# A change to a kernel

A Trainium2 kernel in raw Bass. Each change is traced through the code before it is run; then its result is given, and at the end why.

## The inputs

From the reference program:

~~~python
kernel_name = 'mk_flamingo_gated_d1_seqx_r8_8cf8cb'
~~~

The reference program's inputs, by name, type and shape:

~~~text
x: float32 [32, 64, 512]
ctx_1024: float32 [32, 64, 128]
g_xattn: float32 [1]
g_ffn: float32 [1]
L0_xattn_Wq: float32 [64, 64]
L0_xattn_Wk: float32 [64, 64]
L0_xattn_Wv: float32 [64, 64]
L0_xattn_Wskip: float32 [64, 64]
L0_ffn_kernel: bool [512, 512]
L0_ffn_scale: float32 []
~~~

## The kernel

This version passes the check below.

~~~python
from contextlib import ExitStack
import concourse.bass as bass
from concourse import mybir
F32 = mybir.dt.float32
F16 = mybir.dt.float16
U8 = mybir.dt.uint8
ALU = mybir.AluOpType
ACT = mybir.ActivationFunctionType
AX_X = mybir.AxisListType.X
P = 128
EPS = 1e-5
def live(count):
    return not isinstance(count, int) or count > 0
def flamingo_gated_block(nc, x, ctx, g_xattn, g_ffn, Wq, Wk, Wv, Wskip, signs, scale, out):
    B, C, N = x.shape
    M = ctx.shape[2]
    PAIRS = B * C // P
    NT = N // P
    assert 2 * C == P and M == P and N == 4 * P and PAIRS % 2 == 0 and PAIRS >= 8
    x_pairs = x.rearrange("(t b) c n -> (b c) t n", b=2)
    ctx_pairs = ctx.rearrange("(t b) c m -> (b c) t m", b=2)
    out_pairs = out.rearrange("(t b) c n -> (b c) t n", b=2)
    halves = [slice(0, C), slice(C, 2 * C)]
    with ExitStack() as stack:
        def sbuf(name, shape, dtype=F32):
            return stack.enter_context(nc.sbuf_tensor(name, shape, dtype))
        def bank(name, shape):
            return stack.enter_context(nc.psum_tensor(name, shape, F32))
        def sem(name):
            return stack.enter_context(nc.semaphore(name))
        ident = sbuf("ident", [P, P])
        minus_half = sbuf("minus_half", [P, 2])
        wq_sb = sbuf("wq_sb", [C, C])
        wk_sb = sbuf("wk_sb", [C, C])
        wskip_twice = sbuf("wskip_twice", [C, 2, C])
        wv_twice = sbuf("wv_twice", [C, 2, C])
        gates = sbuf("gates", [P, 4])
        tanh_gates = sbuf("tanh_gates", [P, 2])
        ffn_gain = sbuf("ffn_gain", [P, 1])
        signs_raw = sbuf("signs_raw", [P, NT, N], U8)
        signs_sb = sbuf("signs_sb", [P, NT, N], F16)
        score_w = sbuf("score_w", [P, P])
        skip_w = sbuf("skip_w", [P, P])
        value_w = sbuf("value_w", [P, P])
        x_all = sbuf("x_all", [P, PAIRS, N])
        ctx_in = sbuf("ctx_in", [P, 2, M])
        keys_values = sbuf("keys_values", [P, 2, 2, P])
        up = sbuf("up", [P, 2, N])
        x1 = sbuf("x1", [P, 2, N])
        minus_max = sbuf("minus_max", [P, 2, NT])
        sums = sbuf("sums", [P, 2, NT])
        inv_sums = sbuf("inv_sums", [P, 2, NT])
        probs = sbuf("probs", [P, 2, 2, NT, M])
        probs_t = sbuf("probs_t", [P, 2, N])
        moments = sbuf("moments", [P, 2, 6])
        mean_var = sbuf("mean_var", [P, 2, 2])
        var_eps = sbuf("var_eps", [P, 2])
        minus_mean = sbuf("minus_mean", [P, 2])
        rstd = sbuf("rstd", [P, 2])
        shift = sbuf("shift", [P, 2])
        x1_normed = sbuf("x1_normed", [P, NT, P])
        turned_hi = sbuf("turned_hi", [P, NT, P], F16)
        turned_lo = sbuf("turned_lo", [P, NT, P], F16)
        ps_scores = [bank(f"ps_scores{b}", [P, NT, M]) for b in range(2)]
        ps_probs_t = [bank(f"ps_probs_t{b}", [P, N]) for b in range(2)]
        ps_attn = bank("ps_attn", [P, N])
        ps_turned = bank("ps_turned", [P, NT, P])
        ps_ffn = bank("ps_ffn", [P, N])
        ps_kv = bank("ps_kv", [P, 4, P])
        w_loaded = sem("w_loaded")
        gates_loaded = sem("gates_loaded")
        signs_loaded = sem("signs_loaded")
        x_loaded = [sem(f"x_loaded{k}") for k in range(2)]
        ctx_loaded = [sem(f"ctx_loaded{k}") for k in range(2)]
        stored = sem("stored")
        consts_set = sem("consts_set")
        ident_ready = sem("ident_ready")
        tanh_ready = sem("tanh_ready")
        gain_ready = sem("gain_ready")
        w_products = sem("w_products")
        w_ready = sem("w_ready")
        signs_ready = sem("signs_ready")
        kv_made = sem("kv_made")
        attn_made = sem("attn_made")
        ffn_made = sem("ffn_made")
        x1_turned = sem("x1_turned")
        kv_ready = sem("kv_ready")
        up_ready = sem("up_ready")
        hi_ready = sem("hi_ready")
        probs_t0_ready = sem("probs_t0_ready")
        probs_t1_ready = sem("probs_t1_ready")
        lo_ready = sem("lo_ready")
        x_measured = sem("x_measured")
        x1_ready = sem("x1_ready")
        x1_measured = sem("x1_measured")
        out_ready = sem("out_ready")
        x1_normed_ready = sem("x1_normed_ready")
        scores_made = sem("scores_made")
        max_ready = sem("max_ready")
        exp_ready = sem("exp_ready")
        inv_ready = sem("inv_ready")
        probs_ready = sem("probs_ready")
        probs_turned = sem("probs_turned")
        aggregated = sem("aggregated")
        stats_ready = sem("stats_ready")
        rstd_made = sem("rstd_made")
        norm_ready = sem("norm_ready")
        moments_seen = sem("moments_seen")
        norm_seen = sem("norm_seen")
        block = stack.enter_context(nc.Block())
        def norms_in(t):
            if isinstance(t, int):
                return slice(0 if t + 2 < PAIRS else 1, 2 if t >= 1 else 1)
            return slice(0, 2)
        @block.sync
        def _(sp):
            def load(t, par):
                if live(t - 1):
                    sp.wait_ge(x_measured, t - 1)
                sp.dma_start(x_all[:, t, :], x_pairs[:, t, :]).then_inc(x_loaded[par], 16)
                if live(t - 1):
                    sp.wait_ge(kv_made, t - 1)
                sp.dma_start(ctx_in[:, par, :], ctx_pairs[:, t, :]).then_inc(ctx_loaded[par], 16)
            def store(t):
                sp.wait_ge(out_ready, t + 1)
                sp.dma_start(out_pairs[:, t, :], x_all[:, t, :]).then_inc(stored, 16)
            load(0, 0)
            sp.dma_start(wk_sb[:, :], Wk).then_inc(w_loaded, 16)
            sp.dma_start(wq_sb[:, :], Wq).then_inc(w_loaded, 16)
            load(1, 1)
            for b in range(2):
                sp.dma_start(wv_twice[:, b, :], Wv).then_inc(w_loaded, 16)
                sp.dma_start(wskip_twice[:, b, :], Wskip).then_inc(w_loaded, 16)
            sp.dma_start(signs_raw[:, :, :], signs.rearrange("(k p) f -> p k f", p=P)).then_inc(signs_loaded, 16)
            LAG = 7
            for t in range(2, LAG):
                load(t, t % 2)
            with sp.Fori(LAG, PAIRS - 2, 2) as t:
                for odd in range(2):
                    load(t + odd, (LAG + odd) % 2)
                    store(t + odd - LAG)
            for t in range(PAIRS - 1, PAIRS):
                load(t, t % 2)
            for t in range(PAIRS - 1 - LAG, PAIRS):
                store(t)
            sp.wait_ge(stored, 16 * PAIRS)
        @block.tensor
        def _(pe):
            def kv(t, par):
                pe.wait_ge(ctx_loaded[par], 16 * (t // 2 + 1) if isinstance(t, int) else (t - par) * 8 + 16)
                if live(t):
                    pe.wait_ge(kv_ready, t)
                pe.matmul(ps_kv[:, 0, :], score_w[:, :], ctx_in[:, par, :], start=True, stop=True)
                pe.matmul(ps_kv[:, 1, :], ctx_in[:, par, :], value_w[:, :], start=True, stop=True).then_inc(kv_made, 1)
            def scores(t, par):
                pe.wait_ge(up_ready, t + 1)
                pe.wait_ge(kv_ready, t + 1)
                if live(t):
                    pe.wait_ge(exp_ready, 2 * t)
                for j in range(NT):
                    for b, half in enumerate(halves):
                        mm = pe.matmul(ps_scores[b][:, j, :], up[half, par, j * P:(j + 1) * P],
                                       keys_values[half, par, 0, :], start=True, stop=True)
                mm.then_inc(scores_made, 1)
            def values(t, par):
                pe.wait_ge(probs_t0_ready, t + 1)
                pe.wait_ge(probs_t1_ready, t + 1)
                for b, half in enumerate(halves):
                    mm = pe.matmul(ps_attn[half, :], keys_values[:, par, 1, half], probs_t[:, b, :],
                                   start=False, stop=True, skip_group_check=True)
                mm.then_inc(attn_made, 1)
            def ffn(t):
                pe.wait_ge(hi_ready, t + 1)
                pe.wait_ge(lo_ready, t + 1)
                if live(t):
                    pe.wait_ge(out_ready, t)
                for part in (turned_hi, turned_lo):
                    for k in range(NT):
                        mm = pe.matmul(ps_ffn[:, :], part[:, k, :], signs_sb[:, k, :],
                                       start=part is turned_hi and k == 0, stop=part is turned_lo and k == NT - 1)
                mm.then_inc(ffn_made, 1)
            def skip(t, par):
                if live(t):
                    pe.wait_ge(x1_ready, t)
                pe.matmul(ps_attn[:, :], skip_w[:, :], up[:, par, :], start=True, stop=False, skip_group_check=True)
            def turn_probs(t, par):
                for b in range(2):
                    pe.wait_ge(probs_ready, 2 * t + b + 1)
                    for j in range(NT):
                        mm = pe.transpose(ps_probs_t[b][:, j * P:(j + 1) * P], probs[:, par, b, j, :], ident[:, :])
                    mm.then_inc(probs_turned, 1)
            def turn_x1(t):
                pe.wait_ge(x1_normed_ready, t + 1)
                for k in range(NT):
                    mm = pe.transpose(ps_turned[:, k, :], x1_normed[:, k, :], ident[:, :])
                mm.then_inc(x1_turned, 1)
            def step(t, par, peeled=True):
                if not peeled or 0 <= t < PAIRS:
                    scores(t, par)
                if not peeled or t + 1 < PAIRS:
                    kv(t + 1, 1 - par)
                if not peeled or 2 <= t <= PAIRS + 1:
                    turn_x1(t - 2)
                if not peeled or 1 <= t <= PAIRS:
                    turn_probs(t - 1, 1 - par)
                    skip(t - 1, 1 - par)
                    values(t - 1, 1 - par)
                if not peeled or 2 <= t <= PAIRS + 1:
                    ffn(t - 2)
            pe.wait_ge(w_loaded, 16 * 6)
            for b, half in enumerate(halves):
                pe.matmul(ps_scores[0][half, 0, half], wk_sb[:, :], wq_sb[:, :], start=True, stop=True)
            pe.wait_ge(ident_ready, 2)
            pe.transpose(ps_scores[0][:, 1, 0:C], wskip_twice[:, :, :].rearrange("o b c -> o (b c)"), ident[0:C, 0:C])
            pe.transpose(ps_scores[0][:, 2, 0:C], wv_twice[:, :, :].rearrange("o b c -> o (b c)"),
                         ident[0:C, 0:C]).then_inc(w_products, 1)
            pe.wait_ge(w_ready, 1)
            kv(0, 0)
            for t in range(0, 2):
                step(t, t % 2)
            pe.wait_ge(signs_ready, 1)
            step(2, 0)
            with pe.Fori(3, PAIRS - 2, 2) as t:
                for odd in range(2):
                    step(t + odd, (1 + odd) % 2, peeled=False)
            for t in range(PAIRS - 1, PAIRS + 2):
                step(t, t % 2)
        @block.scalar
        def _(act):
            def head(t):
                act.wait_ge(x1_turned, t + 1)
                if live(t):
                    act.wait_ge(ffn_made, t)
                nc.scalar.activation(turned_hi[:, :, :], ps_turned[:, :, :], ACT.Copy).then_inc(hi_ready, 1)
            def exponentials(t, b, par):
                act.wait_ge(max_ready, 2 * t + b + 1)
                for j in range(NT):
                    last = nc.scalar.activation(probs[:, par, b, j, :], ps_scores[b][:, j, :], ACT.Exp,
                                                bias=minus_max[:, b, j:j + 1], accum_out=sums[:, b, j:j + 1])
                last.then_inc(exp_ready, 1)
            def copy_kv(t, par):
                act.wait_ge(kv_made, t + 1)
                if live(t - 1):
                    act.wait_ge(attn_made, t - 1)
                nc.scalar.activation(keys_values[:, par, :, :], ps_kv[:, 0:2, :], ACT.Copy).then_inc(kv_ready, 1)
            def normalize(t, par):
                act.wait_ge(norm_ready, t + 1)
                nc.scalar.activation(up[:, par, :], x_all[:, t, :], ACT.Identity, bias=shift[:, 0:1],
                                     scale=rstd[:, 0:1]).then_inc(up_ready, 1)
            def copy_probs(t):
                act.wait_ge(probs_turned, 2 * t + 1)
                if live(t):
                    act.wait_ge(attn_made, t)
                nc.scalar.activation(probs_t[:, 0, :], ps_probs_t[0][:, :], ACT.Copy).then_inc(probs_t0_ready, 1)
            def step(t, par, peeled=True):
                now = not peeled or 0 <= t < PAIRS
                if now:
                    exponentials(t, 0, par)
                if not peeled or 2 <= t <= PAIRS + 1:
                    head(t - 2)
                if not peeled or 1 <= t <= PAIRS:
                    copy_probs(t - 1)
                if now:
                    exponentials(t, 1, par)
                if not peeled or t + 1 < PAIRS:
                    copy_kv(t + 1, 1 - par)
                    normalize(t + 1, 1 - par)
            act.dma_start(gates[:, 0:1], g_xattn[None, :].broadcast_to([P, 1])).then_inc(gates_loaded, 16)
            act.dma_start(gates[:, 1:2], g_ffn[None, :].broadcast_to([P, 1])).then_inc(gates_loaded, 16)
            act.dma_start(gates[:, 2:3], scale[None, :].broadcast_to([P, 1])).then_inc(gates_loaded, 16)
            act.wait_ge(gates_loaded, 48)
            nc.scalar.activation(tanh_gates[:, :], gates[:, 0:2], ACT.Tanh).then_inc(tanh_ready, 1)
            for t in range(-1, 3):
                step(t, t % 2)
            with act.Fori(3, PAIRS - 2, 2) as t:
                for odd in range(2):
                    step(t + odd, (1 + odd) % 2, peeled=False)
            for t in range(PAIRS - 1, PAIRS + 2):
                step(t, t % 2)
        @block.vector
        def _(dve):
            def rest(t):
                dve.wait_ge(hi_ready, t + 1)
                nc.vector.tensor_tensor(turned_lo[:, :, :], ps_turned[:, :, :], turned_hi[:, :, :],
                                        ALU.subtract).then_inc(lo_ready, 1)
            def maxima(t, b):
                dve.wait_ge(scores_made, t + 1)
                nc.vector.tensor_reduce(minus_max[:, b, :], ps_scores[b][:, :, :], AX_X, ALU.max,
                                        negate=True).then_inc(max_ready, 1)
            def measure_x(t, par):
                dve.wait_ge(x_loaded[par], 16 * (t // 2 + 1) if isinstance(t, int) else (t - par) * 8 + 16)
                nc.vector.bn_stats(moments[:, 0, :], x_all[:, t, :]).then_inc(x_measured, 1)
            def residual(t, par):
                dve.wait_ge(attn_made, t + 1)
                nc.vector.tensor_tensor(x1[:, par, :], ps_attn[:, :], x_all[:, t, :], ALU.add).then_inc(x1_ready, 1)
                dve.wait_ge(x1_ready, t + 1)
                nc.vector.bn_stats(moments[:, 1, :], x1[:, par, :]).then_inc(x1_measured, 1)
            def statistics(t):
                cols = norms_in(t)
                if cols.start == 0:
                    dve.wait_ge(x_measured, t + 3)
                if cols.stop == 2:
                    dve.wait_ge(x1_measured, t)
                if live(t + 2):
                    dve.wait_ge(norm_ready, t + 2)
                dve.sem_inc(moments_seen, 1)
                if cols.start == 0:
                    last = nc.vector.bn_aggr(mean_var[:, 0, :], moments[:, 0, :])
                if cols.stop == 2:
                    last = nc.vector.bn_aggr(mean_var[:, 1, :], moments[:, 1, :])
                last.then_inc(aggregated, 1)
                dve.wait_ge(aggregated, t + 3)
                nc.vector.tensor_scalar(minus_mean[:, cols], mean_var[:, cols, 0], -1.0, None, ALU.mult)
                nc.vector.tensor_scalar(var_eps[:, cols], mean_var[:, cols, 1], EPS, None,
                                        ALU.add).then_inc(stats_ready, 1)
            def invert(t, b):
                if live(2 * t + b - 1):
                    dve.wait_ge(probs_ready, 2 * t + b - 1)
                dve.wait_ge(exp_ready, 2 * t + b + 1)
                nc.vector.reciprocal(inv_sums[:, b, :], sums[:, b, :]).then_inc(inv_ready, 1)
            def result(t, par):
                dve.wait_ge(ffn_made, t + 1)
                nc.vector.scalar_tensor_tensor(out=x_all[:, t, :], in0=ps_ffn[:, :], scalar=ffn_gain[:, 0:1],
                                               in1=x1[:, par, :], op0=ALU.mult, op1=ALU.add).then_inc(out_ready, 1)
            def copy_probs(t):
                dve.wait_ge(probs_turned, 2 * t + 2)
                if live(t):
                    dve.wait_ge(attn_made, t)
                nc.vector.tensor_copy(probs_t[:, 1, :], ps_probs_t[1][:, :]).then_inc(probs_t1_ready, 1)
            def step(t, par, peeled=True):
                now = not peeled or 0 <= t < PAIRS
                before = not peeled or 1 <= t <= PAIRS
                if not peeled or t >= 3:
                    result(t - 3, 1 - par)
                if now:
                    maxima(t, 0)
                    maxima(t, 1)
                if not peeled or t + 2 < PAIRS:
                    measure_x(t + 2, par)
                if now:
                    invert(t, 0)
                if before:
                    copy_probs(t - 1)
                if not peeled or 2 <= t <= PAIRS + 1:
                    rest(t - 2)
                if now:
                    invert(t, 1)
                if before:
                    residual(t - 1, 1 - par)
                if not peeled or t <= PAIRS:
                    statistics(t)
            nc.vector.memset(minus_half[:, :], -0.5).then_inc(consts_set, 1)
            for w in (score_w, skip_w, value_w):
                nc.vector.memset(w[:, :], 0.0).then_inc(consts_set, 1)
            step(-2, 0)
            dve.wait_ge(tanh_ready, 1)
            nc.vector.tensor_tensor(ffn_gain[:, :], tanh_gates[:, 1:2], gates[:, 2:3], ALU.mult).then_inc(gain_ready, 1)
            dve.wait_ge(w_products, 1)
            dve.wait_ge(consts_set, 4)
            for half in halves:
                nc.vector.tensor_scalar(score_w[half, half], ps_scores[0][half, 0, half], float(C) ** -0.5, None,
                                        ALU.mult)
                nc.vector.tensor_scalar(skip_w[half, half], ps_scores[0][half, 1, 0:C], tanh_gates[half, 0:1], None,
                                        ALU.mult)
                last = nc.vector.tensor_scalar(value_w[half, half], ps_scores[0][half, 2, 0:C],
                                               tanh_gates[half, 0:1], None, ALU.mult)
            last.then_inc(w_ready, 1)
            dve.wait_ge(gain_ready, 1)
            for t in range(-1, 3):
                step(t, t % 2)
            with dve.Fori(3, PAIRS - 4, 2) as t:
                for odd in range(2):
                    step(t + odd, (1 + odd) % 2, peeled=False)
            for t in range(PAIRS - 3, PAIRS + 3):
                step(t, t % 2)
        @block.gpsimd
        def _(pool):
            def norm_factors(t):
                cols = norms_in(t)
                pool.wait_ge(stats_ready, t + 3)
                if live(t + 2) and (not isinstance(t, int) or t + 1 < PAIRS):
                    pool.wait_ge(up_ready, t + 2)
                nc.gpsimd.tensor_tensor(rstd[:, cols], var_eps[:, cols], minus_half[:, cols],
                                        ALU.pow).then_inc(rstd_made, 1)
                pool.wait_ge(rstd_made, t + 3)
                nc.gpsimd.tensor_tensor(shift[:, cols], minus_mean[:, cols], rstd[:, cols],
                                        ALU.mult).then_inc(norm_ready, 1)
            def normalize_x1(t, par):
                pool.wait_ge(norm_ready, t + 4)
                if live(t):
                    pool.wait_ge(x1_turned, t)
                pool.sem_inc(norm_seen, 1)
                nc.gpsimd.tensor_scalar(x1_normed[:, :, :].rearrange("p k n -> p (k n)"), x1[:, par, :],
                                        rstd[:, 1:2], shift[:, 1:2], ALU.mult, ALU.add).then_inc(x1_normed_ready, 1)
            def divide(t, b, par):
                pool.wait_ge(inv_ready, 2 * t + b + 1)
                nc.gpsimd.tensor_tensor(probs[:, par, b, :, :], probs[:, par, b, :, :],
                                        inv_sums[:, b, :, None].broadcast_to([P, NT, M]),
                                        ALU.mult).then_inc(probs_ready, 1)
            def step(t, par, peeled=True):
                now = not peeled or 0 <= t < PAIRS
                if now:
                    divide(t, 0, par)
                if not peeled or t <= PAIRS:
                    norm_factors(t)
                if not peeled or 1 <= t <= PAIRS:
                    normalize_x1(t - 1, 1 - par)
                if now:
                    divide(t, 1, par)
            nc.gpsimd.memset(ident[:, :], 0.0).then_inc(ident_ready, 1)
            pool.wait_ge(ident_ready, 1)
            nc.gpsimd.affine_select(out=ident[:, :], in_=ident[:, :], compare_op=ALU.not_equal, fill=1.0, base=0,
                                    pattern=[[-1, P]], channel_multiplier=1).then_inc(ident_ready, 1)
            pool.wait_ge(consts_set, 1)
            step(-2, 0)
            pool.wait_ge(signs_loaded, 16)
            for k in range(NT):
                last = nc.gpsimd.tensor_scalar(signs_sb[:, k, :], signs_raw[:, k, :], 2.0, -1.0, ALU.mult, ALU.add)
            last.then_inc(signs_ready, 1)
            for t in range(-1, 3):
                step(t, t % 2)
            with pool.Fori(3, PAIRS - 4, 2) as t:
                for odd in range(2):
                    step(t + odd, (1 + odd) % 2, peeled=False)
            for t in range(PAIRS - 3, PAIRS + 2):
                step(t, t % 2)
_INS = ["x", "ctx_1024", "g_xattn", "g_ffn", "L0_xattn_Wq", "L0_xattn_Wk", "L0_xattn_Wv", "L0_xattn_Wskip",
        "L0_ffn_kernel", "L0_ffn_scale"]
def kernel(**inputs):
    import numpy as np
    import concourse.bacc as bacc
    from concourse.bass_utils import run_bass_kernel_spmd as run
    nc = bacc.Bacc("TRN2", target_bir_lowering=False, num_devices=1)
    arrays, args = {}, []
    for name in _INS:
        a = np.ascontiguousarray(inputs[name])
        arrays[f"in_{name}"] = a
        args.append(nc.dram_tensor(f"in_{name}", a.shape, mybir.dt.from_np(a.dtype), kind="ExternalInput").ap())
    shape = inputs["x"].shape
    args.append(nc.dram_tensor("out", shape, F32, kind="ExternalOutput").ap())
    flamingo_gated_block(nc, *args)
    return run(nc, [arrays], core_ids=[0]).results[0]["out"]
~~~

## The check

Each version is built for the chip and then run in the instruction-level simulator with its race detector on. The run must end, and the outputs must be finite and agree with the reference within bounds. A version can fail by a data race, a semaphore race, a deadlock, NaN or inf, wrong values, a read of memory that it has not written, or a refusal by the build. The simulator fills memory that was never written with NaN and refuses most reads of bytes that still belong to an earlier tile.

## Change 1, to the kernel above

~~~diff
--- before.py
+++ after.py
@@ -51,7 +51,7 @@
         sums = sbuf("sums", [P, 2, NT])
         inv_sums = sbuf("inv_sums", [P, 2, NT])
         probs = sbuf("probs", [P, 2, 2, NT, M])
-        probs_t = sbuf("probs_t", [P, 2, N])
+        probs_t = sbuf("probs_t", [P, 2, 2, N])
         moments = sbuf("moments", [P, 2, 6])
         mean_var = sbuf("mean_var", [P, 2, 2])
         var_eps = sbuf("var_eps", [P, 2])
@@ -152,21 +152,22 @@
                     pe.wait_ge(kv_ready, t)
                 pe.matmul(ps_kv[:, 0, :], score_w[:, :], ctx_in[:, par, :], start=True, stop=True)
                 pe.matmul(ps_kv[:, 1, :], ctx_in[:, par, :], value_w[:, :], start=True, stop=True).then_inc(kv_made, 1)
-            def scores(t, par):
-                pe.wait_ge(up_ready, t + 1)
-                pe.wait_ge(kv_ready, t + 1)
-                if live(t):
-                    pe.wait_ge(exp_ready, 2 * t)
+            def scores(t, b, par):
+                if b == 0:
+                    pe.wait_ge(up_ready, t + 1)
+                    pe.wait_ge(kv_ready, t + 1)
+                if live(2 * t + b - 1):
+                    pe.wait_ge(exp_ready, 2 * t + b - 1)
+                half = halves[b]
                 for j in range(NT):
-                    for b, half in enumerate(halves):
-                        mm = pe.matmul(ps_scores[b][:, j, :], up[half, par, j * P:(j + 1) * P],
-                                       keys_values[half, par, 0, :], start=True, stop=True)
+                    mm = pe.matmul(ps_scores[b][:, j, :], up[half, par, j * P:(j + 1) * P],
+                                   keys_values[half, par, 0, :], start=True, stop=True)
                 mm.then_inc(scores_made, 1)
             def values(t, par):
                 pe.wait_ge(probs_t0_ready, t + 1)
                 pe.wait_ge(probs_t1_ready, t + 1)
                 for b, half in enumerate(halves):
-                    mm = pe.matmul(ps_attn[half, :], keys_values[:, par, 1, half], probs_t[:, b, :],
+                    mm = pe.matmul(ps_attn[half, :], keys_values[:, par, 1, half], probs_t[:, par, b, :],
                                    start=False, stop=True, skip_group_check=True)
                 mm.then_inc(attn_made, 1)
             def ffn(t):
@@ -183,30 +184,36 @@
                 if live(t):
                     pe.wait_ge(x1_ready, t)
                 pe.matmul(ps_attn[:, :], skip_w[:, :], up[:, par, :], start=True, stop=False, skip_group_check=True)
-            def turn_probs(t, par):
-                for b in range(2):
-                    pe.wait_ge(probs_ready, 2 * t + b + 1)
-                    for j in range(NT):
-                        mm = pe.transpose(ps_probs_t[b][:, j * P:(j + 1) * P], probs[:, par, b, j, :], ident[:, :])
-                    mm.then_inc(probs_turned, 1)
+            def turn_probs(t, b, par):
+                pe.wait_ge(probs_ready, 2 * t + b + 1)
+                for j in range(NT):
+                    mm = pe.transpose(ps_probs_t[b][:, j * P:(j + 1) * P], probs[:, par, b, j, :], ident[:, :])
+                mm.then_inc(probs_turned, 1)
             def turn_x1(t):
                 pe.wait_ge(x1_normed_ready, t + 1)
                 for k in range(NT):
                     mm = pe.transpose(ps_turned[:, k, :], x1_normed[:, k, :], ident[:, :])
                 mm.then_inc(x1_turned, 1)
             def step(t, par, peeled=True):
-                if not peeled or 0 <= t < PAIRS:
-                    scores(t, par)
+                now = not peeled or 0 <= t < PAIRS
+                before = not peeled or 1 <= t <= PAIRS
+                if now:
+                    scores(t, 0, par)
+                if before:
+                    turn_probs(t - 1, 1, 1 - par)
+                if now:
+                    scores(t, 1, par)
+                if not peeled or t >= 3:
+                    ffn(t - 3)
+                if before:
+                    values(t - 1, 1 - par)
+                if not peeled or 2 <= t <= PAIRS + 1:
+                    turn_x1(t - 2)
                 if not peeled or t + 1 < PAIRS:
                     kv(t + 1, 1 - par)
-                if not peeled or 2 <= t <= PAIRS + 1:
-                    turn_x1(t - 2)
-                if not peeled or 1 <= t <= PAIRS:
-                    turn_probs(t - 1, 1 - par)
-                    skip(t - 1, 1 - par)
-                    values(t - 1, 1 - par)
-                if not peeled or 2 <= t <= PAIRS + 1:
-                    ffn(t - 2)
+                if now:
+                    turn_probs(t, 0, par)
+                    skip(t, par)
             pe.wait_ge(w_loaded, 16 * 6)
             for b, half in enumerate(halves):
                 pe.matmul(ps_scores[0][half, 0, half], wk_sb[:, :], wq_sb[:, :], start=True, stop=True)
@@ -216,14 +223,15 @@
                          ident[0:C, 0:C]).then_inc(w_products, 1)
             pe.wait_ge(w_ready, 1)
             kv(0, 0)
-            for t in range(0, 2):
+            for t in range(0, 3):
                 step(t, t % 2)
             pe.wait_ge(signs_ready, 1)
-            step(2, 0)
-            with pe.Fori(3, PAIRS - 2, 2) as t:
+            for t in range(3, 5):
+                step(t, t % 2)
+            with pe.Fori(5, PAIRS - 2, 2) as t:
                 for odd in range(2):
                     step(t + odd, (1 + odd) % 2, peeled=False)
-            for t in range(PAIRS - 1, PAIRS + 2):
+            for t in range(PAIRS - 1, PAIRS + 3):
                 step(t, t % 2)
         @block.scalar
         def _(act):
@@ -247,24 +255,23 @@
                 act.wait_ge(norm_ready, t + 1)
                 nc.scalar.activation(up[:, par, :], x_all[:, t, :], ACT.Identity, bias=shift[:, 0:1],
                                      scale=rstd[:, 0:1]).then_inc(up_ready, 1)
-            def copy_probs(t):
+            def copy_probs(t, par):
                 act.wait_ge(probs_turned, 2 * t + 1)
-                if live(t):
-                    act.wait_ge(attn_made, t)
-                nc.scalar.activation(probs_t[:, 0, :], ps_probs_t[0][:, :], ACT.Copy).then_inc(probs_t0_ready, 1)
+                if live(t - 1):
+                    act.wait_ge(attn_made, t - 1)
+                nc.scalar.activation(probs_t[:, par, 0, :], ps_probs_t[0][:, :], ACT.Copy).then_inc(probs_t0_ready, 1)
             def step(t, par, peeled=True):
                 now = not peeled or 0 <= t < PAIRS
                 if now:
                     exponentials(t, 0, par)
+                    exponentials(t, 1, par)
+                if not peeled or t + 1 < PAIRS:
+                    normalize(t + 1, 1 - par)
+                    copy_kv(t + 1, 1 - par)
                 if not peeled or 2 <= t <= PAIRS + 1:
                     head(t - 2)
-                if not peeled or 1 <= t <= PAIRS:
-                    copy_probs(t - 1)
-                if now:
-                    exponentials(t, 1, par)
-                if not peeled or t + 1 < PAIRS:
-                    copy_kv(t + 1, 1 - par)
-                    normalize(t + 1, 1 - par)
+                if now:
+                    copy_probs(t, par)
             act.dma_start(gates[:, 0:1], g_xattn[None, :].broadcast_to([P, 1])).then_inc(gates_loaded, 16)
             act.dma_start(gates[:, 1:2], g_ffn[None, :].broadcast_to([P, 1])).then_inc(gates_loaded, 16)
             act.dma_start(gates[:, 2:3], scale[None, :].broadcast_to([P, 1])).then_inc(gates_loaded, 16)
@@ -284,15 +291,18 @@
                 nc.vector.tensor_tensor(turned_lo[:, :, :], ps_turned[:, :, :], turned_hi[:, :, :],
                                         ALU.subtract).then_inc(lo_ready, 1)
             def maxima(t, b):
-                dve.wait_ge(scores_made, t + 1)
+                dve.wait_ge(scores_made, 2 * t + b + 1)
                 nc.vector.tensor_reduce(minus_max[:, b, :], ps_scores[b][:, :, :], AX_X, ALU.max,
                                         negate=True).then_inc(max_ready, 1)
             def measure_x(t, par):
                 dve.wait_ge(x_loaded[par], 16 * (t // 2 + 1) if isinstance(t, int) else (t - par) * 8 + 16)
                 nc.vector.bn_stats(moments[:, 0, :], x_all[:, t, :]).then_inc(x_measured, 1)
             def residual(t, par):
+                if live(t - 1):
+                    dve.wait_ge(out_ready, t - 1)
                 dve.wait_ge(attn_made, t + 1)
                 nc.vector.tensor_tensor(x1[:, par, :], ps_attn[:, :], x_all[:, t, :], ALU.add).then_inc(x1_ready, 1)
+            def measure_x1(t, par):
                 dve.wait_ge(x1_ready, t + 1)
                 nc.vector.bn_stats(moments[:, 1, :], x1[:, par, :]).then_inc(x1_measured, 1)
             def statistics(t):
@@ -322,31 +332,33 @@
                 dve.wait_ge(ffn_made, t + 1)
                 nc.vector.scalar_tensor_tensor(out=x_all[:, t, :], in0=ps_ffn[:, :], scalar=ffn_gain[:, 0:1],
                                                in1=x1[:, par, :], op0=ALU.mult, op1=ALU.add).then_inc(out_ready, 1)
-            def copy_probs(t):
+            def copy_probs(t, par):
                 dve.wait_ge(probs_turned, 2 * t + 2)
-                if live(t):
-                    dve.wait_ge(attn_made, t)
-                nc.vector.tensor_copy(probs_t[:, 1, :], ps_probs_t[1][:, :]).then_inc(probs_t1_ready, 1)
+                if live(t - 1):
+                    dve.wait_ge(attn_made, t - 1)
+                nc.vector.tensor_copy(probs_t[:, par, 1, :], ps_probs_t[1][:, :]).then_inc(probs_t1_ready, 1)
             def step(t, par, peeled=True):
                 now = not peeled or 0 <= t < PAIRS
                 before = not peeled or 1 <= t <= PAIRS
+                if now:
+                    maxima(t, 0)
+                if before:
+                    copy_probs(t - 1, 1 - par)
+                if now:
+                    maxima(t, 1)
+                    invert(t, 0)
+                if not peeled or t + 2 < PAIRS:
+                    measure_x(t + 2, par)
                 if not peeled or t >= 3:
                     result(t - 3, 1 - par)
-                if now:
-                    maxima(t, 0)
-                    maxima(t, 1)
-                if not peeled or t + 2 < PAIRS:
-                    measure_x(t + 2, par)
-                if now:
-                    invert(t, 0)
                 if before:
-                    copy_probs(t - 1)
+                    residual(t - 1, 1 - par)
+                if now:
+                    invert(t, 1)
+                if before:
+                    measure_x1(t - 1, 1 - par)
                 if not peeled or 2 <= t <= PAIRS + 1:
                     rest(t - 2)
-                if now:
-                    invert(t, 1)
-                if before:
-                    residual(t - 1, 1 - par)
                 if not peeled or t <= PAIRS:
                     statistics(t)
             nc.vector.memset(minus_half[:, :], -0.5).then_inc(consts_set, 1)
@@ -398,15 +410,13 @@
                                         inv_sums[:, b, :, None].broadcast_to([P, NT, M]),
                                         ALU.mult).then_inc(probs_ready, 1)
             def step(t, par, peeled=True):
-                now = not peeled or 0 <= t < PAIRS
-                if now:
+                if not peeled or 0 <= t < PAIRS:
                     divide(t, 0, par)
+                    divide(t, 1, par)
                 if not peeled or t <= PAIRS:
                     norm_factors(t)
                 if not peeled or 1 <= t <= PAIRS:
                     normalize_x1(t - 1, 1 - par)
-                if now:
-                    divide(t, 1, par)
             nc.gpsimd.memset(ident[:, :], 0.0).then_inc(ident_ready, 1)
             pool.wait_ge(ident_ready, 1)
             nc.gpsimd.affine_select(out=ident[:, :], in_=ident[:, :], compare_op=ALU.not_equal, fill=1.0, base=0,
~~~

### Trace

1. The diff in order:
 - `probs_t` becomes `[P, 2, 2, N]`, indexed by `par`.
 - `scores(t, b, par)` increments `scores_made` once per half, into bank `ps_scores[b]`.
 - `values` reads `probs_t[:, par, b, :]`.
 - `turn_probs(t, b, par)` is split, still one `probs_turned` per half.
 - PE step order is now scores0(t), turn1(t-1), scores1(t), ffn(t-3), values(t-1), turn_x1(t-2), kv(t+1), turn0(t), skip(t). The loop is `Fori(5, PAIRS - 2, 2)` and the tail ends at PAIRS+2.
 - ACT order: exp0, exp1, normalize(t+1), copy_kv(t+1), head(t-2), copy_probs(t).
 - DVE: `maxima` waits `2 * t + b + 1`; `residual` gains an `out_ready` wait; `measure_x1` is split off; the order changes.
 - Pool: both divides come first.

2. Counts of `scores_made`. Order (0,0)=1, (0,1)=2, (1,0)=3, so (t,b) gives 2t+b+1, which is what `maxima` waits for. `pe.wait_ge(exp_ready, 2 * t + b - 1)` equals the count after exp(t-1,b). For t=3, b=1 that is 6, and exp(2,1) is sixth. Thus the bank and `minus_max[:, b]` are free before reuse. At t=0 neither half waits; the setup products in `ps_scores[0]` were drained by `w_ready`. Each half now fills its own bank alone.

3. `probs_turned`. PE step 0 issues turn0(0)=1; step 1 issues turn1(0)=2, then turn0(1)=3. ACT waits `2 * t + 1`, DVE `2 * t + 2`: both match. May turn0(t) overwrite `ps_probs_t[0]` while ACT still reads pair t-1? `values(t-1)`, earlier in the same PE step, waits `probs_t0_ready` ≥ t. Bank 1 is rewritten by turn1(t-1) after `values(t-2)` waited `probs_t1_ready` ≥ t-1. Both close.

4. `probs_t` slots. ACT writes pair t into slot t%2 after `attn_made` ≥ t-1, the count left by values(t-2), the slot's last reader. DVE uses the same formula. For t=0 and 1 no wait is emitted and the slots are fresh; for t=2 the wait is 1, meaning values(0). Writers and reader use the same `par`: DVE passes `1 - par` with t-1, as PE does.

5. `normalize` now precedes `copy_kv`, losing the `attn_made` wait that stood ahead of it. Does it overwrite `up[:, 1 - par]` while skip(t-1) still reads it? In ACT step t, exp0(t) waits `max_ready` 2t+1, which follows `scores_made` 2t+1 from scores0(t). On PE, scores0(t) stands directly after skip(t-1). The Trainium skill's tensor engine page says MATMULs start and complete in program order, so skip(t-1) and the older scores(t-1) are finished. At t=1, normalize(2) rewrites slot 0 after scores0(1), behind skip(0). At t=-1 and 0 the slots are fresh.

6. `keys_values` slot 1-par: `copy_kv(t+1)` waits `attn_made` ≥ t, i.e. values(t-1), its last reader. `kv(t+1)` waits `kv_ready` ≥ t+1, so `ps_kv` is drained.

7. `ps_attn`. skip(t) opens the group at the end of step t after `x1_ready` ≥ t, meaning residual(t-1) has read. values(t) closes it in step t+1; the PE work between goes to other banks, so no other `start=True` clears its bits.

8. `ps_turned` and the ffn delay. turn_x1(t-2) follows ffn(t-3), which waited `hi_ready` and `lo_ready` ≥ t-2, so both readers of the old transpose are done. head(t-2) waits `ffn_made` ≥ t-2 before rewriting `turned_hi`; rest(t-2) waits for that head's `hi_ready`, which also covers `turned_lo`. ffn(t-3) waits `out_ready` ≥ t-3 before rewriting `ps_ffn`.

9. `x1`. residual(t-1) writes slot 1-par, whose old pair t-3 is read by result(t-3), normalize_x1(t-3) and measure_x1(t-3). The new wait `out_ready` ≥ t-2 is result(t-3)'s count, emitted just before. That result waited on ffn, hence on turn_x1(t-3) and the normalization. measure_x1(t-3) was waited for through `x1_measured` in statistics(t-2). measure_x1(t-1) waits `x1_ready` ≥ t, and its moments feed statistics(t), waiting `x1_measured` ≥ t. The previous reader of those moments finished, since statistics(t-1) waited `aggregated`.

10. `sums`, `inv_sums`, `probs`. exp0(t) rewrites `sums[:, 0]`: invert(t-1,0) led to divide, then turn0(t-1) on PE, before scores0(t). exp1(t) rewrites `sums[:, 1]`: turn1(t-1) stands before scores1(t). `probs[:, par]` was last read by turn0/turn1(t-2), on PE before scores0(t). invert(t,b) waits `probs_ready` ≥ 2t+b-1, the divide of pair t-1.

11. Pool. norm_factors(t+1) rewrites `rstd[:, 1]` and `shift[:, 1]`, read by normalize_x1(t-1). Its `stats_ready` comes from statistics(t+1), after rest(t-1), which needs head(t-1), turn_x1(t-1) and thus normalize_x1(t-1). `up_ready` ≥ t+2 guards column 0.

12. Can step t block? DVE copy_probs(t-1) needs turn1(t-1), needing only scores0(t) and divide1(t-1) from earlier. result(t-3) needs ffn(t-3), whose hi and lo came from step t-1. residual(t-1) needs values(t-1), whose copies are ACT step t-1 and DVE earlier in step t. copy_kv(t+1) needs kv(t+1), behind turn_x1(t-2), supplied by Pool step t-1. rest(t-2) needs head(t-2), behind copy_kv. turn0(t) needs divide0(t), fed by invert(t,0), already past. skip(t) needs residual(t-1), also past. statistics(t) needs norm_factors(t-1); norm_factors(t) then needs normalize(t+1). No arrow returns to a later item. SP store(t-7) needs DVE step t-4, which does not need load(t+1).

13. Ends. With PAIRS=8 the PE loop runs t=5, giving steps 5 and 6; parities 1, 0 are correct. The tail is 7..10, and step 10 runs ffn(7). DVE's tail reaches 10, result(7); ACT's reaches 9, head(7). ffn(0) is in step 3, after `signs_ready`.

14. Legality and space. Shapes per operand are unchanged; banks total eight; growth is 4 KiB per partition. The fixed buffers are near 41 KiB plus 2 KiB per pair, so the growth matters only near the limit.

15. Forecast: the riskiest new access is normalize(t+1) writing `up` ahead of the `attn_made` wait. It is closed by `act.wait_ge(max_ready, 2 * t + b + 1)` through PE order. No fault was found, so the version should pass.

Verdict before the run: it passes the check (chance of passing: 92 in 100).

### Result

The version passed the check.

## Why change 1 passed

A near version failed with a data race:

~~~text
RaceCondition: Single-core race (core 0)
WRITE(x1) without proper synchronization with prior op READ(x1) which is DVE instruction #58, but this WRITE is only synchronized with DVE instructions through #54.
Prior Instruction I-941 : DVE TensorScalarPtr out=[dt.float32@x_all_set:R[DVE_tmp_939][[8192, 128], [1, 512]]] in=[dt.float32@ps_ffn_set:[[512, 128], [1, 512]], dt.float32@ffn_gain_set:[[1, 128], [1, 1]], dt.float32@x1_set:[[1024, 128], [1, 512]]] op0=AluOpType.mult reverse0=False op1=AluOpType.add reverse1=False apply_transpose=False is_tensor_scalar_addr=False is_scalar_tensor_tensor=True is_tensor_tensor_scan=False negate_second_output=False  update:S[out_ready]++1
[cut]
~~~

From that version to this one:

~~~diff
--- before.py
+++ after.py
@@ -299,4 +299,6 @@
                 nc.vector.bn_stats(moments[:, 0, :], x_all[:, t, :]).then_inc(x_measured, 1)
             def residual(t, par):
+                if live(t - 1):
+                    dve.wait_ge(out_ready, t - 1)
                 dve.wait_ge(attn_made, t + 1)
                 nc.vector.tensor_tensor(x1[:, par, :], ps_attn[:, :], x_all[:, t, :], ALU.add).then_inc(x1_ready, 1)
~~~

The change could most easily have broken at `x1`. residual(t-1) overwrites the slot that result(t-3) reads, and the new order puts `result` directly ahead of `residual` on the Vector engine. The new lines `if live(t - 1):` / `dve.wait_ge(out_ready, t - 1)` make residual(t-1) wait for count t-2, which result(t-3) leaves.

In the near version only `attn_made` stood there. That wait goes back through values(t-1) and `probs_t1_ready` to the step's Vector copy_probs(t-1). After that copy the step issues maxima(t,1), invert(t,0), measure_x(t+2) and result(t-3): four instructions, which fits "through #54" and the reader at #58. The message gives the reader as the instruction that updates `out_ready`; it does not print the write's own line, but `residual` is the only code that writes `x1`.

In the old kernel `result` opened the step. The wait of `invert` on `exp_ready` covers `maxima`, issued after `result`, so `result` was covered before `residual`.

The rule comes from the message: Vector queue order alone does not order this write after this read; a wait must reach the reader. The Vector page of the Trainium skill measures same-engine read-after-write.

The trace in hindsight. The forecast was right. Step 9 decided it: it found result(t-3) as the old slot's reader and the wait that covers it, though step 15 ranked `normalize` as riskier.

A slip, in step 11: "`up_ready` ≥ t+2 guards column 0". The step speaks of norm_factors(t+1), whose wait is t+3; t+2 belongs to norm_factors(t). The guard holds either way.

The space doubt in step 14 closes: the message's `x_all` step of 8192 elements is 16 pairs of 512, so 32 KiB beside about 41 KiB. No step rested on left-out lines.

To carry over. When instructions on one queue are reordered, check for each overwritten slot which wait covers its last reader on the same engine; a wait between them may have been doing that work only through an instruction issued after that reader.
